# A change to a kernel

A Trainium2 kernel in raw Bass. Each change is traced through the code before it is run; then its result is given, and at the end why.

## The inputs

From the reference program:

~~~python
kernel_name = 'mk_xattn_ffn_d1_seqx_r2_7a6f9c'
~~~

The reference program's inputs, by name, type and shape:

~~~text
x: float32 [8, 1024, 512]
ctx_2048: float32 [8, 1601, 1024]
mask_BxS2_if0: int32 [8, 1601]
L0_xattn_W_in: float32 [512, 512]
L0_xattn_b_in: float32 [512]
L0_xattn_g_res: float32 [512]
L0_xattn_g_init: float32 [1024]
L0_ffn_Wq: float32 [512, 512]
L0_ffn_Wk: float32 [512, 512]
L0_ffn_Wv: float32 [512, 512]
L0_ffn_Wqa: float32 [512, 64]
L0_ffn_Wqb: float32 [64, 512]
L0_ffn_Wka: float32 [512, 64]
L0_ffn_Wkb: float32 [64, 512]
L0_ffn_Wg1a: float32 [512, 16]
L0_ffn_Wg1b: float32 [16, 512]
L0_ffn_bg1: float32 [512]
L0_ffn_Wg2a: float32 [512, 16]
L0_ffn_Wg2b: float32 [16, 512]
L0_ffn_bg2: float32 [512]
L0_ffn_We: float32 [512, 4]
L0_ffn_Wga: float32 [512, 64]
L0_ffn_Wgb: float32 [64, 512]
L0_ffn_norm_w: float32 [64]
L0_ffn_Wo: float32 [512, 512]
~~~

## The kernel

This version passes the check below. Parts that the changes do not touch are left out, as marked.

~~~python
import math
from contextlib import ExitStack
import concourse.bass as bass
from concourse import mybir
ALU = mybir.AluOpType
ACT = mybir.ActivationFunctionType
AX = mybir.AxisListType
F32 = mybir.dt.float32
BF16 = mybir.dt.bfloat16
I32 = mybir.dt.int32
F32R = mybir.dt.float32r
LOOP_FROM, UNROLL = 4, 2
P = 128
D = 512
KC = D // P
H, DK = 8, 64
PAIRS = H // 2
NE = 4
SLOTS = 1 + NE
LORA, GLR = 64, 16
LN_EPS = 1e-5
RMS_EPS = 1e-5
NORMALIZER = 16.0
# ... lines 24 to 30 stand in the diff
def xattn_ffn(nc, x, ctx_in, lens, w_in, b_in, g_res, g_init, wq, wk, wv, wqa, wqb, wka, wkb,
              wg1a, wg1b, bg1, wg2a, wg2b, bg2, we, wga, wgb, norm_w, wo, out):
    B, S, _ = x.shape
# ... lines 34 to 44 left out
    with stack:
        def sb(name, shape, dt=F32):
            return stack.enter_context(nc.sbuf_tensor(name, shape, dt))
        def sem(name):
            return stack.enter_context(nc.semaphore(name))
        pair_z, pair_o, pair_a, pair_r = (stack.enter_context(nc.psum_tensor(f"pair_{n}", [P, 2, D], F32)) for n in "zoar")
        bank = [half[:, j, :] for half, j in ((pair_z, 0), (pair_z, 1), (pair_o, 1), (pair_r, 1),
                                              (pair_o, 0), (pair_a, 0), (pair_a, 1), (pair_r, 0))]
        ident = sb("ident", [P, P])
# ... lines 54 to 60 stand in the diff
        row_no = sb("row_no", [P, 1])
        bias_rows = sb("bias_rows", [P, 1])
# ... lines 63 to 69 stand in the diff
        g_res_s = sb("g_res_s", [P, KC])
        b_in_s = sb("b_in_s", [P, D])
        g_init_s = sb("g_init_s", [P, D])
        norm_col = sb("norm_col", [P, 1])
# ... lines 74 to 78 left out
        xs = sb("xs", [P, 2, D])
# ... lines 80 to 88 left out
        idle = sb("idle", [P, 1])
# ... lines 90 to 101 stand in the diff
        x1 = sb("x1", [P, D])
        xn_hi = sb("xn_hi", [P, KC, P], F32R)
# ... lines 104 to 109 stand in the diff
        l_max = sb("l_max", [P, 1])
        l_sub = sb("l_sub", [P, NE])
# ... lines 112 to 118 left out
        fac = sb("fac", [P, 1])
        fac_q = sb("fac_q", [P, 1])
        onehot_t = sb("onehot_t", [NE, P], BF16)
        mask2 = sb("mask2", [P, 2, P])
        cum_mat1 = sb("cum_mat1", [P, P], F32R)
        cum_mat2 = sb("cum_mat2", [P, P], F32R)
        half_r = sb("half_r", [P, 2], F32R)
        z2_half = sb("z2_half", [P, 2, NE], F32R)
        q1 = sb("q1", [P, D])
        k1 = sb("k1", [P, D])
        q2 = sb("q2", [P, D])
        v = sb("v", [P, 2, D])
# ... lines 131 to 137 stand in the diff
        k2_sum = sb("k2_sum", [P, H])
        k2_rec = sb("k2_rec", [P, H])
        e1p = sb("e1p", [P, D])
        e1m = sb("e1m", [P, D])
        resid = e1m
        e2p = sb("e2p", [P, D])
        e2m = sb("e2m", [P, D])
# ... lines 145 to 147 left out
        kt2 = sb("kt2", [P, D])
        q1_t = sb("q1_t", [P, PAIRS, P])
        k1_t = k1[:, :].rearrange("p (a t) -> p a t", a=PAIRS)
        q2_t = sb("q2_t", [P, PAIRS, P])
        k2_t = k2_exp[:, :].rearrange("p (a t) -> p a t", a=PAIRS)
        att1 = sb("att1", [P, 2, PAIRS, P])
        state = sb("state", [P, PAIRS, SLOTS, DK])
        o = sb("o", [P, D])
# ... lines 156 to 164 stand in the diff
        w_up_rows = x1_late
# ... lines 166 to 172 left out
        offs = scratch[1][:, 0, 0:NCOL].rearrange("p (b c) -> p b c", b=B)
# ... lines 174 to 180 stand in the diff
        thr = scratch[2][:, 1, 0:TB + 1]
        col_no = scratch[2][:, 2, :]
        row_start = scratch[2][:, 3, 0:NT].rearrange("p (b t) -> p b t", b=B)
        before = scratch[3][:, 0, 0:NT].rearrange("p (b t) -> p b t", b=B)
# ... lines 185 to 193 left out
        s = {n: sem(n) for n in """
# ... lines 195 to 198 left out
            dep_made dep_copied dep_moved xb_made ctx_scaled resid_made w_made x1_made x1_stats x1_mean x1_var x1_rs
            xn_turned xn_hi_made xn_lo_made x1_moved
# ... lines 201 to 214 stand in the diff
        res_out = [sem(f"res_out{j}") for j in range(2)]
# ... lines 216 to 218 left out
        def at(eng, semaphore, tile):
            if isinstance(tile, int):
                if tile < 0:
                    return
                tile = min(tile, NT - 1)
            eng.wait_ge(semaphore, tile + 1)
        def summed(eng, tile, parts=2 * NE + 1):
            eng.wait_ge(s["o_sum"], (2 * NE + 1) * tile + parts)
        def heads(a):
            return a.rearrange("p (h d) -> p h d", h=H)
        def over_heads(col):
            return col.unsqueeze(2).to_broadcast([P, H, DK])
# ... lines 231 to 238 left out
        def live(tile):
            return not isinstance(tile, int) or 0 <= tile < NT
        block = stack.enter_context(nc.Block())
        @block.sync
        def _(sp):
            sp.wait_ge(s["consts_made"], 1)
            for b in range(B):
                sp.dma_start(lens_i[b * LCF:(b + 1) * LCF, :],
# ... lines 247 to 259 stand in the diff
            def load_ctx(t, par):
                at(sp, s["dep_made"], t - 2)
                at(sp, s["ctx_sq"], t - 2)
                row = sp.value_load(first_row[0:1, bass.ds(t, 1)], min_val=0, max_val=B * PLEN - P)
                sp.dma_start(ctx[:, par, :], ctx_rows[bass.ds(row, P), :]).then_inc(ctx_loaded[par], 16)
            load_x(0, 0)
# ... lines 266 to 271 stand in the diff
                    load_x(i + 1, 1 - u)
                if live(i):
                    at(sp, s["dep_copied"], i)
                    sp.dma_start(depool_last[:, :], depool[P - 1:P, :].unsqueeze(1).to_broadcast([1, P, D])).then_inc(s["dep_moved"], 16)
                if live(i - 2):
                    at(sp, s["res_made"], i - 2)
                    sp.dma_start(out_rows[bass.ds((i - 2) * P, P), :], x1_late[:, u, :]).then_inc(res_out[u], 16)
# ... lines 279 to 288 left out
        def _(pool):
            g = nc.gpsimd
            g.memset(lens_rows, 0)
# ... lines 292 to 298 stand in the diff
            g.memset(ident[:, :], 0.0)
            g.memset(cum_mat[:, :], 0.0)
            g.memset(half_z[:, :], 1.0 / NORMALIZER)
            g.memset(minus_half[:, :], -0.5)
# ... lines 303 to 310 stand in the diff
                   allow_small_or_imprecise_dtypes=True)
# ... lines 312 to 319 left out
            def then(ins):
                nonlocal done
                done += 1
                ins.then_inc(s["consts_selected"], 1)
                pool.wait_ge(s["consts_selected"], done)
# ... lines 325 to 336 left out
            then(g.affine_select(out=bias_rows[:, :], in_=bias_rows[:, :], compare_op=ALU.not_equal, fill=1.0,
                            base=-(96 + GLR), pattern=[[0, 1]], channel_multiplier=1))
# ... lines 339 to 344 stand in the diff
                if live(a):
# ... lines 346 to 349 left out
                    g.tensor_tensor(rs_a[:, :], var_a[:, :], minus_half[:, 0:2], ALU.pow).then_inc(s["a_rs"], 1)
# ... lines 351 to 356 left out
                if live(a):
# ... lines 358 to 361 left out
                    g.tensor_tensor(xs[:, pa, :], xs[:, pa, :], b_in_s[:, :], ALU.add).then_inc(s["xb_made"], 1)
                if live(b):
# ... lines 364 to 366 left out
                    g.tensor_copy(x1_late[:, pb, :], x1[:, :]).then_inc(s["x1_moved"], 1)
                if live(a):
                    at(pool, s["ctx_sq"], a)
                    g.tensor_tensor(ctx[:, pa, 0:D], ctx[:, pa, 0:D], g_init_s[:, :], ALU.mult).then_inc(s["ctx_scaled"], 1)
                if live(b):
                    for z, hi, lo in ((0, "l_hi1_made", "l_lo1_made"), (1, "l_hi2_made", "l_lo2_made")):
                        at(pool, s[hi], b)
# ... lines 374 to 385 stand in the diff
                    at(pool, s["kvd_made"], b - 2)
                    at(pool, s["k1_turned"], b - 1)
                    g.tensor_tensor(kt1[:, pb, :], k1[:, :], e1m[:, :], ALU.mult).then_inc(s["kt1_made"], 1)
                    at(pool, s["gt2_exped"], b)
# ... lines 390 to 395 stand in the diff
                    at(pool, s["x1_made"], a - 1)
                    at(pool, s["xb_made"], a)
                    g.tensor_tensor(resid[:, :], depool[:, :], xs[:, pa, :], ALU.add).then_inc(s["resid_made"], 1)
                    at(pool, s["x1_var"], a)
                    g.tensor_tensor(rs2[:, pa:pa + 1], var2[:, :], minus_half[:, 0:1], ALU.pow).then_inc(s["x1_rs"], 1)
# ... lines 401 to 407 left out
        def _(act):
# ... lines 409 to 427 left out
            for z, (src, bias) in enumerate(((wg1b, bg1), (wg2b, bg2))):
                for r0 in (64, 64 + GLR, 96):
                    sc.dma_start(w_z_rows[r0:r0 + GLR, z, :], src).then_inc(s["small_in"], 16)
                for r0 in (96 + GLR, 97 + GLR):
                    sc.dma_start(w_z_rows[r0:r0 + 1, z, :], bias.unsqueeze(0)).then_inc(s["small_in"], 16)
            act.wait_ge(s["small_in"], 16 * SMALL)
# ... lines 434 to 436 left out
            sc.copy(w_up_lo[64:P, 1, :], w_z_rows[64:P, 1, :]).then_inc(s["weights_rounded"], 1)
            for n, (stage, hi) in enumerate(zip(w_stage, (wq_hi, wk_hi, wv_hi))):
                for k in range(KC):
                    act.wait_ge(s["centred"], n * KC + k + 1)
                    sc.copy(hi[:, k, :], stage[k][:, :]).then_inc(s["weights_rounded"], 1)
# ... lines 442 to 447 stand in the diff
                if live(a):
                    moved(act, ctx_loaded, a, pa)
                    at(act, s["ctx_var"], a - 1)
                    at(act, s["o_turned"], a - 3)
# ... lines 452 to 457 stand in the diff
                    at(act, s["fac_made"], b - 1)
                    at(act, s["x1_rs"], b)
                    sc.activation(l_exp[:, :], l_sub[:, :], ACT.Exp, scale=rs2[:, pb:pb + 1], accum_out=l_sum[:, :]).then_inc(s["l_exp_made"], 1)
# ... lines 461 to 464 left out
                    sc.copy(up_hi[64:P, 2 * P:3 * P], bank[2][64:P, 2 * P:3 * P]).then_inc(s["up_hi_made"], 1)
# ... lines 466 to 469 left out
                                  bias=start_bias[:, bass.ds(a, 1)]).then_inc(s["carry_made"], 1)
# ... lines 471 to 476 stand in the diff
                    at(act, s["g_exp"], b)
                    sc.activation(sig[:, :], sig[:, :], ACT.Ln, bias=1.0).then_inc(s["g_ln"], 1)
                    at(act, s["g_ln"], b)
                    sc.activation(sig[:, :], sig[:, :], ACT.Exp, scale=-1.0).then_inc(s["sig_made"], 1)
                    at(act, s["z_neg"], b)
                    sc.activation(gate_l[:, :, :], gate_l[:, :, :], ACT.Exp).then_inc(s["z_exp"], 1)
                    at(act, s["z_exp"], b)
                    sc.activation(gate_l[:, :, :], gate_l[:, :, :], ACT.Ln, bias=1.0).then_inc(s["z_ln"], 1)
# ... lines 485 to 487 left out
                    sc.mul(k1[:, :], bank[3][:, :], rs2[:, pb:pb + 1]).then_inc(s["k1_copied"], 1)
                if live(a):
                    at(act, s["dist_pos"], a)
                    at(act, s["dep_made"], a - 1)
                    sc.activation(decay_w[:, :], dist_p[:, :], ACT.Exp, scale=LN_A).then_inc(s["decay_made"], 1)
                if live(b):
# ... lines 494 to 499 stand in the diff
                    sc.copy(gate_hi[:, 0, :], gate_l[:, 0, :]).then_inc(s["l_hi1_made"], 1)
                    sc.copy(gate_hi[:, 1, :], gate_l[:, 1, :]).then_inc(s["l_hi2_made"], 1)
                    at(act, s["k2_subbed"], b)
                    sc.activation(k2_exp[:, :], k2_exp[:, :], ACT.Exp).then_inc(s["k2_exped"], 1)
# ... lines 504 to 508 left out
                    sc.activation(e1m[:, :], bank[0][:, :], ACT.Exp, scale=-1.0).then_inc(s["gt1_exped"], 1)
# ... lines 510 to 512 left out
                    sc.activation(e2p[:, :], bank[1][:, :], ACT.Exp)
                    sc.activation(e2m[:, :], bank[1][:, :], ACT.Exp, scale=-1.0).then_inc(s["gt2_exped"], 1)
# ... lines 515 to 520 stand in the diff
                    at(act, s["kvd_made"], b - 2)
# ... lines 522 to 527 left out
                if live(b):
# ... lines 529 to 534 left out
                    for j in range(2):
                        last = sc.activation(dv[:, :, j, 1:SLOTS],
# ... lines 537 to 557 stand in the diff
                    turned = bank[1][:, :].rearrange("p (c t) -> p c t", c=KC)
                    sc.copy(xn_hi[:, :, :], turned).then_inc(s["xn_hi_made"], 1)
            run(act, step)
        @block.tensor
        def _(pe):
            te = nc.tensor
            mm = te.matmul
# ... lines 565 to 594 left out
            pe.wait_ge(s["g_scaled"], 1)
# ... lines 596 to 598 left out
            pe.wait_ge(s["g_scaled"], 2)
            def rows(j):
                return slice(DK * j, DK * j + DK)
            def turn(bk, src):
# ... lines 603 to 612 stand in the diff
                return mm(dst, x_lo[:, k, :], w_hi[:, k, :], start=False, stop=(k == KC - 1))
            def step(i, u):
                a, b, c = i, i - 1, i - 2
                pa, pb, pc = u, 1 - u, u
                def head_cols(pr, j):
                    return slice((2 * pr + j) * DK, (2 * pr + j + 1) * DK)
                def attention(kt, qt, first):
                    for pr in range(PAIRS):
                        for j in range(2):
                            last = mm(pair_a[:, j, pr * P:(pr + 1) * P], kt[rows(j), pr, :], qt[rows(j), pr, :],
                                      start=first and pr == 0, stop=not first, skip_group_check=True)
                    return last
# ... lines 625 to 645 left out
                def gates():
                    for which, (x_part, w_part) in enumerate(((up_hi, w_up_hi), (up_hi, w_up_lo), (up_lo, w_up_hi))):
                        last = mm(bank[2][:, :], x_part[0:LORA, P:2 * P], w_part[0:LORA, 1, :], start=(which == 0), stop=(which == 2))
                        if which < 2:
                            mm(bank[which][:, :], up_hi[64:98 + GLR, (1 + which) * P:(2 + which) * P], w_part[64:98 + GLR, 1, :],
                               start=True, stop=True)
# ... lines 652 to 667 stand in the diff
                    at(pe, s["k1_t_made"], c)
                if live(a):
                    moved(pe, x_in, a, pa)
                    at(pe, s["dep_copied"], a - 1)
                    turn(4, xs[:, pa]).then_inc(s["xhat_turned"], 1)
                    at(pe, s["tri_made"], a)
                    mm(bank[3][:, 0:P], ones_b[:, :], tri_bound[:, :], start=True, stop=True)
                    mm(bank[3][:, P:P + 1], tri_bound[:, :], ones_b[:, 0:1], start=True, stop=True).then_inc(s["cum_made"], 1)
                if live(c):
                    at(pe, s["a2_masked"], c)
                    attention(k1_t, q1_t, False).then_inc(s["a1_made"], 1)
# ... lines 679 to 684 stand in the diff
                    at(pe, s["x1_made"], b)
                    for k in range(KC):
                        if k == 2:
                            at(pe, s["onehot_made"], b)
                            te.transpose(bank[0][0:NE, 0:P], onehot[:, :], ident[:, :]).then_inc(s["hot_turned"], 1)
# ... lines 690 to 693 left out
                    gates().then_inc(s["z_made"], 1)
                    at(pe, s["a1_masked"], b - 1)
                    mm(bank[6][:, P:2 * P], onehot_t[:, :], onehot_t[:, :], start=True, stop=True).then_inc(s["same_made"], 1)
# ... lines 697 to 765 left out
                if live(c):
                    at(pe, s["dep_copied"], c + 2)
                    for k in range(KC):
                        for j in range(2):
# ... lines 770 to 780 stand in the diff
                    at(pe, s["kt1_made"], b)
# ... lines 782 to 805 stand in the diff
        def _(dve):
            ve = nc.vector
            n = 0
            def then(ins):
                nonlocal n
                n += 1
                ins.then_inc(s["prologue_step"], 1)
                dve.wait_ge(s["prologue_step"], n)
# ... lines 814 to 890 left out
            ve.tensor_tensor(low_lo[:, :, 0:2 * P], w_low, low_hi[:, :, 0:2 * P].bitcast(F32), ALU.subtract)
            then(ve.tensor_tensor(low_lo[:, :, 2 * P:2 * P + NE], we_s[:, :, :],
# ... lines 893 to 900 stand in the diff
            last.then_inc(s["g_scaled"], 1)
            dve.wait_ge(s["g_scaled"], 1)
# ... lines 903 to 906 left out
            for k in range(KC):
                last = ve.tensor_copy(w_in_hi[:, k, :], w_stage[1][k][:, :])
            then(last)
# ... lines 910 to 915 stand in the diff
                both = pair_a[:, :, :].rearrange("p j (a t) -> p j a t", a=PAIRS)
                def over_both(mask):
                    return mask.unsqueeze(1).unsqueeze(1).to_broadcast([P, 2, PAIRS, P])
                if live(a):
# ... lines 920 to 939 stand in the diff
                    ve.tensor_scalar(l_sub[:, :], logits, l_max[:, 0:1], None, ALU.subtract).then_inc(s["l_sub_made"], 1)
                    ve.scalar_tensor_tensor(l_rank[:, :], logits, l_max[:, 0:1], rank[:, :], ALU.is_equal,
                                            ALU.mult).then_inc(s["l_read"], 1)
                    at(dve, s["l_read"], b)
                    ve.tensor_reduce(l_best[:, :], l_rank[:, :], AX.X, ALU.max).then_inc(s["l_best_made"], 1)
# ... lines 945 to 947 left out
                if live(a):
                    moved(dve, x_in, a, pa)
                    ve.bn_stats(stat[:, :], xs[:, pa, :]).then_inc(s["x_stats"], 1)
# ... lines 951 to 983 left out
                if live(a):
                    at(dve, s["xhat_t_made"], a)
                    ve.tensor_tensor(xhat_lo[:, :, :], bank[4][:, :].rearrange("p (c t) -> p c t", c=KC),
                                     xhat_hi[:, :, :].bitcast(F32), ALU.subtract).then_inc(s["xhat_lo_made"], 1)
                if live(b):
                    at(dve, s["z_made"], b)
                    at(dve, s["silu_made"], b - 1)
                    ve.tensor_scalar(sig[:, :], bank[2][:, :], -1.0, 87.0, ALU.mult, ALU.min).then_inc(s["g_neg"], 1)
                    at(dve, s["dec_made"], b - 1)
                    ve.tensor_scalar(gate_l[:, :, :], pair_z[:, :, :], -1.0, 87.0, ALU.mult, ALU.min).then_inc(s["z_neg"], 1)
                    at(dve, s["same_made"], b)
# ... lines 995 to 1001 stand in the diff
                                     half_z[:, :].unsqueeze(2).to_broadcast([P, 2, NE]), ALU.mult)
                    ve.tensor_scalar(onehot_late[:, pb, :], l_rank[:, :], l_best[:, 0:1], None, ALU.is_equal)
# ... lines 1004 to 1006 left out
                if live(a):
                    at(dve, s["dist_made"], a)
                    at(dve, s["dep_made"], a - 1)
                    ve.tensor_scalar(dist_p[:, :], dist[:, :], 0.0, None, ALU.max).then_inc(s["dist_pos"], 1)
# ... lines 1011 to 1024 left out
                    ve.tensor_tensor(g_silu[:, pb, :], bank[2][:, :], sig[:, :], ALU.mult).then_inc(s["silu_made"], 1)
# ... lines 1026 to 1056 left out
                if live(c):
                    at(dve, s["o_base_made"], c)
                    summed(dve, c, 2 * NE)
# ... lines 1060 to 1072 stand in the diff
                    ve.tensor_reduce(o_ss[:, :], heads(o_sq[:, :]), AX.X, ALU.add).then_inc(s["o_summed"], 1)
                    at(dve, s["o_summed"], c)
# ... lines 1075 to 1085 stand in the diff
                    if not isinstance(a, int) or a > 0:
                        dve.wait_ge(s["dep_moved"], 16 * a)
                    ve.scalar_tensor_tensor(depool[:, :], depool_last[:, :], carry_w[:, 0:1], bank[4][:, :], ALU.mult,
                                            ALU.add).then_inc(s["dep_copied"], 1)
                if live(c):
                    at(dve, s["kv0_made"], c)
                    kept = state[:, 0:2, 1:SLOTS, :]
                    ve.tensor_tensor(kept, kept, bank[6][:, :].rearrange("p (a e d) -> p a e d", a=2, e=NE),
                                     ALU.add).then_inc(s["kv0_added"], 1)
                    at(dve, s["kv1_made"], c)
                    kept = state[:, 2:4, 1:SLOTS, :]
                    ve.tensor_tensor(kept, kept, bank[5][:, :].rearrange("p (a e d) -> p a e d", a=2, e=NE),
                                     ALU.add).then_inc(s["kv1_added"], 1)
                    at(dve, s["o_gated_made"], c)
                    at(dve, s["o_rs_made"], c)
                    at(dve, s["o_turned"], c - 1)
# ... lines 1102 to 1113 stand in the diff
                    ve.tensor_tensor(kept, kept, bank[4][:, 0:PAIRS * DK].rearrange("p (a d) -> p a d", a=PAIRS),
                                     ALU.add).then_inc(s["state_added"], 1)
                if live(a):
# ... lines 1117 to 1120 left out
                    ve.scalar_tensor_tensor(x1[:, :], bank[7][:, :], rs_a[:, 0:1], resid[:, :], ALU.mult,
                                            ALU.add).then_inc(s["x1_made"], 1)
                    at(dve, s["x1_made"], a)
                    ve.bn_stats(stat2[:, :], x1[:, :]).then_inc(s["x1_stats"], 1)
# ... lines 1125 to 1130 left out
                    ve.tensor_scalar(var2[:, :], mv2[:, 1:2], LN_EPS, None, ALU.add).then_inc(s["x1_var"], 1)
                if live(b):
                    at(dve, s["dec_exped"], b)
# ... lines 1134 to 1143 stand in the diff
                    ve.tensor_tensor(x1_late[:, pc, :], bank[2][:, :], x1_late[:, pc, :], ALU.add).then_inc(s["res_made"], 1)
# ... lines 1145 to 1163 left out
~~~

## The check

Each version is built for the chip and then run in the instruction-level simulator with its race detector on. The run must end, and the outputs must be finite and agree with the reference within bounds. A version can fail by a data race, a semaphore race, a deadlock, NaN or inf, wrong values, a read of memory that it has not written, or a refusal by the build. The simulator fills memory that was never written with NaN and refuses most reads of bytes that still belong to an earlier tile.

## Change 1, to the kernel above

~~~diff
--- before.py
+++ after.py
@@ -24,7 +24,7 @@
 SCALE = DK ** -0.5
 LOGP = -0.001
 B_COEF = math.exp(LOGP)
-WEIGHTS = 5 + 3 * KC
+WEIGHTS = 1 + 3 * KC
 SELECTED = 10
 SMALL = 6 + 5 + 4 + 2 * 5
 LN_A = math.log(-math.expm1(LOGP))
@@ -54,7 +54,6 @@
         triu = sb("triu", [P, P])
         triu_b = sb("triu_b", [P, P], BF16)
         ones_b = sb("ones_b", [P, P], BF16)
-        cum_mat = sb("cum_mat", [P, P])
         half_z = sb("half_z", [P, 2])
         rank = sb("rank", [P, NE])
         minus_half = sb("minus_half", [P, H])
@@ -63,7 +62,7 @@
         keep = sb("keep", [P, NT + UNROLL])
         wq_hi, wk_hi, wv_hi, w_in_hi = (sb(n, [P, KC, D], F32R) for n in ("wq_hi", "wk_hi", "wv_hi", "w_in_hi"))
         wq_lo, wk_lo, wv_lo, w_in_lo = (sb(n, [P, KC, D], F32R) for n in ("wq_lo", "wk_lo", "wv_lo", "w_in_lo"))
-        wo_s = sb("wo_s", [P, KC, D])
+        wo_hi, wo_lo = (sb(n, [P, KC, D], F32R) for n in ("wo_hi", "wo_lo"))
         low_hi, low_lo = (sb(n, [P, KC, 2 * P + NE], F32R) for n in ("low_hi", "low_lo"))
         we_s = sb("we_s", [P, KC, NE])
         w_up_hi, w_up_lo = (sb(n, [P, 2, D], F32R) for n in ("w_up_hi", "w_up_lo"))
@@ -90,12 +89,13 @@
         rs2 = sb("rs2", [P, 2])
         xhat_hi = sb("xhat_hi", [P, KC, P], F32R)
         xhat_lo = sb("xhat_lo", [P, KC, P], F32R)
+        o_t_hi, o_t_lo = xhat_hi, xhat_lo
         tri_bound = sb("tri_bound", [P, P], BF16)
-        dist = sb("dist", [P, P])
         decay_w = sb("decay_w", [P, P])
         dist_p = decay_w
         in_past = sb("in_past", [P, P])
         w_depool = decay_w
+        cum_mat = decay_w
         depool = sb("depool", [P, D])
         depool_last = sb("depool_last", [P, D])
         carry_w = sb("carry_w", [P, 1])
@@ -104,6 +104,7 @@
         xn_lo = sb("xn_lo", [P, KC, P], F32R)
         x1_late = sb("x1_late", [P, 2, D])
         low_tok = sb("low_tok", [P, 3 * P])
+        dist = low_tok[:, 0:P]
         up_hi = sb("up_hi", [P, 3 * P], F32R)
         up_lo = sb("up_lo", [P, 2 * P], F32R)
         lo_rows = sb("lo_rows", [P, 2])
@@ -131,7 +132,7 @@
         v_e = sb("v_e", [P, NE, D])
         gate_l = sb("gate_l", [P, 2, D])
         gate_hi, gate_lo = (sb(n, [P, 2, D], F32R) for n in ("gate_hi", "gate_lo"))
-        sig = sb("sig", [P, D])
+        sig = q2
         g_silu = sb("g_silu", [P, 2, D])
         k2_max = sb("k2_max", [P, H])
         k2_exp = sb("k2_exp", [P, D])
@@ -156,9 +157,8 @@
         o_ss = sb("o_ss", [P, H])
         o_var = sb("o_var", [P, H])
         o_rs = sb("o_rs", [P, H])
-        o_n = sb("o_n", [P, D])
+        o_n = q1
         o_sq = o_n
-        o_t = sb("o_t", [P, KC, P])
         ctx_bin = o_n[:, :].bitcast(BF16)
         ones, mean_of, mean_of_q = mask2[:, 0, :], mask2[:, 1, :], dist[:, :]
         lens_rows = in_past[:, :].bitcast(I32)
@@ -174,7 +174,8 @@
         ends = scratch[1][:, 1, 0:NCOL].rearrange("p (b c) -> p b c", b=B)
         wrapped = scratch[1][:, 2, 0:NCOL]
         hi_no = scratch[1][:, 3, 0:NCOL]
-        w_stage = [[sig, q2, q1, k1], [x1, e1p, e1m, e2p], [o, e2m, q1_t[:, :, :].rearrange("p a t -> p (a t)"), k2_exp]]
+        w_stage = [[depool, q2, q1, k1], [x1, e1p, e1m, e2p], [o, e2m, q1_t[:, :, :].rearrange("p a t -> p (a t)"), k2_exp]]
+        wo_rows = [xs[:, 1, :], depool_last[:, :], *(state[:, :, :, :].rearrange("p a s d -> p (a s d)")[:, j * D:(j + 1) * D] for j in range(2))]
         w_low = kt1[:, :, :].rearrange("p a n -> p (a n)").rearrange("p (c n) -> p c n", c=KC)
         w_in_rows = ctx[:, :, :].rearrange("p a n -> p (a n)").rearrange("p (c n) -> p c n", c=KC)
         lo_no = scratch[2][:, 0, 0:NCOL]
@@ -201,14 +202,14 @@
             low_made low_out low_turned low_copied l_max_made l_read l_sub_made l_best_made onehot_made hot_rs_made l_exp_made fac_made facq_made
             q1_made k1_made v_made q1_copied k1_copied v_copied
             k2_made q2_copied k2_maxed k2_subbed k2_exped k2_summed k2_reced
-            z_made z_neg z_exp z_ln l_made l_hi1_made l_hi2_made l_lo1_made l_lo2_made g_neg g_exp g_ln sig_made silu_made
+            wo_in wo_scaled wo_rounded wo_split zeroed z_made z_neg z_exp z_ln l_made l_hi1_made l_hi2_made l_lo1_made l_lo2_made g_neg g_exp g_ln sig_made silu_made
             hot_turned hot_t_made same_made same_used
             gt1_made gt2_made dec_made gt1_exped gt2_exped dec_exped dec_kept
             qt1_made qt2_made k2d_made kt1_made kt2_made
             q1_turned k1_turned q2_turned k2_turned up_hi_made q1_t_made k1_t_made q2_t_made k2_t_made
             a1_made a2_made a1_masked a2_masked state_first o_base_made o_half_made o_made o_sum o_sq_made kv0_made kv1_made kvd_made kv0_added kv1_added
             state_added state_made o_summed o_var_made o_rs_made o_gated_made o_n_made
-            o_turned o_t_made y_made res_made
+            o_turned o_hi_made o_t_made y_made res_made
             """.split()}
         x_in = [sem(f"x_in{j}") for j in range(2)]
         ctx_loaded = [sem(f"ctx_loaded{j}") for j in range(2)]
@@ -247,13 +248,14 @@
                              lens[b, 0:LCF * P].rearrange("(c k) -> c k", k=P)).then_inc(s["lens_in"], 16)
             sp.dma_start(lens_i[B * LCF:NCOL, 0:TAIL], lens[:, LCF * P:PLEN]).then_inc(s["lens_in"], 16)
             sp.dma_start(w_in_rows, w_in.rearrange("(c p) n -> p c n", p=P)).then_inc(s["weights_in"], 16)
-            wo_by_head = wo.rearrange("(a m j d) n -> m j d a n", a=2, m=2, j=2)
-            for m in range(2):
-                for j in range(2):
-                    sp.dma_start(wo_s[m * DK:(m + 1) * DK, 2 * j:2 * j + 2, :], wo_by_head[m, j]).then_inc(s["weights_in"], 16)
             for stage, src in zip(w_stage, (wq, wk, wv)):
                 for k in range(KC):
                     sp.dma_start(stage[k][:, :], src[k * P:(k + 1) * P, :]).then_inc(s["weights_in"], 16)
+            wo_by_head = wo.rearrange("(a m j d) n -> m j d a n", a=2, m=2, j=2)
+            for j in range(2):
+                for a in range(2):
+                    for m in range(2):
+                        sp.dma_start(wo_rows[2 * j + a][m * DK:(m + 1) * DK], wo_by_head[m, j][:, a, :]).then_inc(s["wo_in"], 16)
             def load_x(t, par):
                 at(sp, s["resid_made"], t - 2)
                 sp.dma_start(xs[:, par, :], x_rows[bass.ds(t * P, P), :]).then_inc(x_in[par], 16)
@@ -266,6 +268,7 @@
             sp.wait_ge(s["tables_ready"], 1)
             sp.wait_ge(s["w_in_turned"], 1)
             load_ctx(0, 0)
+            sp.wait_ge(s["zeroed"], 1)
             def step(i, u):
                 if not isinstance(i, int) or i + 1 < NT:
                     load_ctx(i + 1, 1 - u)
@@ -292,7 +295,7 @@
             g.memset(ones, 1.0)
             g.memset(w_up_rows[:, :, :], 0.0)
             g.memset(w_z_rows[:, :, :], 0.0)
-            g.memset(low_tok[:, :], 0.0)
+            g.memset(low_tok[:, P:3 * P], 0.0)
             g.memset(ones_b[:, :], 1.0)
             g.memset(mean_of, 1.0 / D)
             g.memset(mean_of_q, SCALE / D)
@@ -303,8 +306,6 @@
             g.memset(bias_rows[:, :], 0.0)
             g.memset(keep[:, :], 1.0)
             g.memset(w_low[:, :, :], 0.0)
-            g.memset(state[:, :, :, :], 0.0)
-            g.memset(depool_last[:, :], 0.0)
             g.iota(row_no[:, :], pattern=[[0, 1]], base=1, channel_multiplier=1,
                    allow_small_or_imprecise_dtypes=True)
             g.iota(rank[:, :], pattern=[[-1, NE]], base=NE, channel_multiplier=0,
@@ -339,6 +340,16 @@
             then(g.affine_select(out=bias_rows[:, :], in_=bias_rows[:, :], compare_op=ALU.not_equal, fill=1.0,
                             base=-(97 + GLR), pattern=[[0, 1]], channel_multiplier=1))
             then(g.memset(keep[:, 0:NT].rearrange("p (b t) -> p b t", t=TB)[:, :, 0:1], 0.0))
+            pool.wait_ge(s["small_in"], 16 * SMALL)
+            for k in range(KC):
+                pool.wait_ge(s["wo_in"], 16 * 2 * KC)
+                g.tensor_scalar(wo_rows[k], wo_rows[k], norm_col[:, 0:1], 0.0, ALU.mult, ALU.add).then_inc(s["wo_scaled"], 1)
+            for k in range(KC):
+                pool.wait_ge(s["wo_rounded"], k + 1)
+                g.tensor_tensor(wo_lo[:, k, :], wo_rows[k], wo_hi[:, k, :].bitcast(F32), ALU.subtract).then_inc(s["wo_split"], 1)
+            pool.wait_ge(s["wo_split"], KC)
+            g.memset(state[:, :, :, :], 0.0)
+            g.memset(depool_last[:, :], 0.0).then_inc(s["zeroed"], 1)
             def step(i, u):
                 a, b, c = i, i - 1, i - 2
                 pa, pb, pc = u, 1 - u, u
@@ -374,12 +385,6 @@
                         at(pool, s["dec_made"], b - 1)
                         g.tensor_tensor(gate_lo[:, z, :], gate_l[:, z, :], gate_hi[:, z, :].bitcast(F32),
                                         ALU.subtract).then_inc(s[lo], 1)
-                if live(c):
-                    at(pool, s["o_sq_made"], c)
-                    at(pool, s["silu_made"], c)
-                    g.tensor_tensor(o[:, :], o[:, :], g_silu[:, pc, :], ALU.mult).then_inc(s["o_gated_made"], 1)
-                    at(pool, s["o_var_made"], c)
-                    g.tensor_tensor(o_rs[:, :], o_var[:, :], minus_half[:, :], ALU.pow).then_inc(s["o_rs_made"], 1)
                 if live(b):
                     at(pool, s["gt1_exped"], b)
                     at(pool, s["k1_copied"], b)
@@ -390,6 +395,12 @@
                     at(pool, s["k2_exped"], b)
                     at(pool, s["kt2_made"], b - 1)
                     g.tensor_tensor(e2m[:, :], k2_exp[:, :], e2m[:, :], ALU.mult).then_inc(s["k2d_made"], 1)
+                if live(c):
+                    at(pool, s["o_sq_made"], c)
+                    at(pool, s["silu_made"], c)
+                    g.tensor_tensor(o[:, :], o[:, :], g_silu[:, pc, :], ALU.mult).then_inc(s["o_gated_made"], 1)
+                    at(pool, s["o_var_made"], c)
+                    g.tensor_tensor(o_rs[:, :], o_var[:, :], minus_half[:, :], ALU.pow).then_inc(s["o_rs_made"], 1)
                 if live(a):
                     at(pool, s["dep_copied"], a)
                     at(pool, s["kt1_made"], a - 1)
@@ -442,6 +453,9 @@
             act.wait_ge(s["centred"], 3 * KC + 1)
             sc.copy(low_hi[:, :, 0:2 * P], w_low)
             sc.copy(low_hi[:, :, 2 * P:2 * P + NE], we_s[:, :, :]).then_inc(s["weights_rounded"], 1)
+            for k in range(KC):
+                act.wait_ge(s["wo_scaled"], k + 1)
+                sc.copy(wo_hi[:, k, :], wo_rows[k]).then_inc(s["wo_rounded"], 1)
             def step(i, u):
                 a, b, c = i, i - 1, i - 2
                 pa, pb, pc = u, 1 - u, u
@@ -452,6 +466,7 @@
                     sc.activation(ctx_bin, ctx[:, pa, :], ACT.Square, accum_out=ctx_ss[:, :]).then_inc(s["ctx_sq"], 1)
                     at(act, s["xhat_turned"], a)
                     at(act, s["w_made"], a - 1)
+                    at(act, s["y_made"], a - 3)
                     sc.copy(xhat_hi[:, :, :], bank[4][:, :].rearrange("p (c t) -> p c t", c=KC)).then_inc(s["xhat_t_made"], 1)
                 if live(b):
                     at(act, s["l_sub_made"], b)
@@ -471,6 +486,7 @@
                 if live(b):
                     at(act, s["q1_made"], b)
                     at(act, s["qt1_made"], b - 1)
+                    at(act, s["o_turned"], b - 2)
                     sc.mul(q1[:, :], bank[7][:, :], rs2[:, pb:pb + 1]).then_inc(s["q1_copied"], 1)
                     at(act, s["g_neg"], b)
                     sc.activation(sig[:, :], sig[:, :], ACT.Exp).then_inc(s["g_exp"], 1)
@@ -494,6 +510,7 @@
                     at(act, s["k2_made"], b)
                     at(act, s["facq_made"], b)
                     at(act, s["qt2_made"], b - 1)
+                    at(act, s["silu_made"], b)
                     sc.mul(q2[:, :], bank[6][:, :], fac_q[:, 0:1]).then_inc(s["q2_copied"], 1)
                     at(act, s["l_made"], b)
                     at(act, s["dec_made"], b - 1)
@@ -515,6 +532,7 @@
                 if live(c):
                     summed(act, c)
                     at(act, s["o_turned"], c - 1)
+                    at(act, s["qt1_made"], b)
                     sc.activation(o_sq[:, :], o[:, :], ACT.Square).then_inc(s["o_sq_made"], 1)
                 if live(b):
                     at(act, s["v_made"], b)
@@ -537,21 +555,21 @@
                                       bank[2][:, 8:8 + 2 * PAIRS * NE].rearrange("p (a j s) -> p a j s", a=PAIRS, j=2)[:, :, j, :],
                                       ACT.Exp)
                     last.then_inc(s["dec_exped"], 1)
-                if live(c):
-                    at(act, s["o_turned"], c)
-                    at(act, s["y_made"], c - 1)
-                    sc.copy(o_t[:, :, :], bank[6][:, :].rearrange("p (c t) -> p c t", c=KC)).then_inc(s["o_t_made"], 1)
-                if live(b):
-                    at(act, s["q1_turned"], b)
+                    at(act, s["q2_turned"], b)
                     at(act, s["o_made"], b - 1)
-                    sc.copy(q1_t[:, :, :], bank[3][:, :].rearrange("p (a t) -> p a t", a=PAIRS)).then_inc(s["q1_t_made"], 1)
-                    at(act, s["k1_turned"], b)
-                    sc.copy(k1_t, bank[4][:, :].rearrange("p (a t) -> p a t", a=PAIRS)).then_inc(s["k1_t_made"], 1)
-                    at(act, s["q2_turned"], b)
                     sc.copy(q2_t[:, :, :], bank[5][:, :].rearrange("p (a t) -> p a t", a=PAIRS)).then_inc(s["q2_t_made"], 1)
                     at(act, s["k2_turned"], b)
                     at(act, s["a2_made"], b - 1)
                     sc.copy(k2_t, bank[0][:, :].rearrange("p (a t) -> p a t", a=PAIRS)).then_inc(s["k2_t_made"], 1)
+                    at(act, s["q1_turned"], b)
+                    sc.copy(q1_t[:, :, :], bank[3][:, :].rearrange("p (a t) -> p a t", a=PAIRS)).then_inc(s["q1_t_made"], 1)
+                if live(c):
+                    at(act, s["o_turned"], c)
+                    at(act, s["w_made"], a)
+                    sc.copy(o_t_hi[:, :, :], bank[7][:, :].rearrange("p (c t) -> p c t", c=KC)).then_inc(s["o_hi_made"], 1)
+                if live(b):
+                    at(act, s["k1_turned"], b)
+                    sc.copy(k1_t, bank[4][:, :].rearrange("p (a t) -> p a t", a=PAIRS)).then_inc(s["k1_t_made"], 1)
                 if live(a):
                     at(act, s["xn_turned"], a)
                     at(act, s["v_made"], a - 1)
@@ -603,10 +621,6 @@
                 for k in range(KC):
                     last = te.transpose(bank[bk][:, k * P:(k + 1) * P], src[:, k * P:(k + 1) * P], ident[:, :])
                 return last
-            def product(bk, lhs_t, w):
-                for k in range(KC):
-                    last = mm(bank[bk][:, :], lhs_t[:, k, :], w[:, k, :], start=(k == 0), stop=(k == KC - 1))
-                return last
             def times(dst, x_hi, x_lo, w_hi, w_lo, k):
                 mm(dst, x_hi[:, k, :], w_hi[:, k, :], start=(k == 0), stop=False)
                 mm(dst, x_hi[:, k, :], w_lo[:, k, :], start=False, stop=False)
@@ -652,16 +666,10 @@
                     return last
                 def keys(k):
                     return times(bank[3][:, :], xn_hi, xn_lo, wk_hi, wk_lo, k)
-                if live(c):
-                    at(pe, s["q2_t_made"], c)
-                    at(pe, s["k2_t_made"], c)
-                    at(pe, s["o_t_made"], c - 1)
-                    attention(k2_t, q2_t, True).then_inc(s["a2_made"], 1)
                 if live(b):
                     at(pe, s["xn_lo_made"], b)
-                    at(pe, s["res_made"], b - 2)
                     for k in range(KC):
-                        last = times(bank[2][:, 0:2 * P + NE], xn_hi, xn_lo, low_hi, low_lo, k)
+                        last = times(bank[1][:, 0:2 * P + NE], xn_hi, xn_lo, low_hi, low_lo, k)
                     last.then_inc(s["low_made"], 1)
                 if live(c):
                     at(pe, s["q1_t_made"], c)
@@ -679,6 +687,7 @@
                 if live(b):
                     at(pe, s["low_out"], b)
                     at(pe, s["l_read"], b)
+                    at(pe, s["res_made"], b - 2)
                     for h in range(3):
                         last = te.transpose(bank[2][:, h * P:(h + 1) * P], low_tok[:, h * P:(h + 1) * P], ident[:, :])
                     last.then_inc(s["low_turned"], 1)
@@ -770,11 +779,13 @@
                             last = mm(bank[4][rows(j), k * DK:(k + 1) * DK], kt1[:, pc, head_cols(k, j)],
                                       v[:, pc, head_cols(k, j)], start=True, stop=True)
                     last.then_inc(s["kvd_made"], 1)
-                if live(c):
-                    at(pe, s["o_n_made"], c)
-                    at(pe, s["kv0_added"], c)
-                    turn(6, o_n).then_inc(s["o_turned"], 1)
-                if live(b):
+                if live(b):
+                    at(pe, s["qt2_made"], b)
+                    at(pe, s["kv1_added"], b - 1)
+                    turn(5, e2p).then_inc(s["q2_turned"], 1)
+                    at(pe, s["kt2_made"], b)
+                    at(pe, s["gt1_exped"], b)
+                    turn(0, kt2).then_inc(s["k2_turned"], 1)
                     at(pe, s["qt1_made"], b)
                     at(pe, s["v_copied"], b)
                     turn(3, e1p).then_inc(s["q1_turned"], 1)
@@ -782,24 +793,29 @@
                     at(pe, s["state_added"], b - 1)
                     at(pe, s["dep_copied"], b + 1)
                     turn(4, kt1[:, pb]).then_inc(s["k1_turned"], 1)
-                    at(pe, s["qt2_made"], b)
-                    at(pe, s["kv1_added"], b - 1)
-                    turn(5, e2p).then_inc(s["q2_turned"], 1)
-                    at(pe, s["kt2_made"], b)
-                    at(pe, s["gt1_exped"], b)
-                    turn(0, kt2).then_inc(s["k2_turned"], 1)
-                if live(c):
-                    at(pe, s["o_t_made"], c)
-                    at(pe, s["dec_exped"], c + 1)
-                    for k in range(2):
-                        mm(bank[2][:, :], o_t[:, k, :], wo_s[:, k, :], start=(k == 0), stop=False)
+                if live(c):
+                    at(pe, s["o_n_made"], c)
+                    at(pe, s["x1_made"], c + 2)
+                    turn(7, o_n).then_inc(s["o_turned"], 1)
                 if live(a):
                     at(pe, s["x1_made"], a)
                     at(pe, s["gt2_exped"], a - 1)
                     turn(1, x1).then_inc(s["xn_turned"], 1)
-                if live(c):
-                    for k in range(2, KC):
-                        last = mm(bank[2][:, :], o_t[:, k, :], wo_s[:, k, :], start=False, stop=(k == KC - 1))
+                if live(b):
+                    at(pe, s["q2_t_made"], b)
+                    at(pe, s["k2_t_made"], b)
+                    at(pe, s["kv0_added"], b - 1)
+                    attention(k2_t, q2_t, True).then_inc(s["a2_made"], 1)
+                if live(c):
+                    at(pe, s["o_hi_made"], c)
+                    at(pe, s["dec_exped"], c + 1)
+                    pe.wait_ge(s["wo_split"], KC)
+                    for k in range(KC):
+                        mm(bank[2][:, :], o_t_hi[:, k, :], wo_hi[:, k, :], start=(k == 0), stop=False)
+                        mm(bank[2][:, :], o_t_hi[:, k, :], wo_lo[:, k, :], start=False, stop=False)
+                    at(pe, s["o_t_made"], c)
+                    for k in range(KC):
+                        last = mm(bank[2][:, :], o_t_lo[:, k, :], wo_hi[:, k, :], start=False, stop=(k == KC - 1))
                     last.then_inc(s["y_made"], 1)
             run(pe, step)
         @block.vector
@@ -893,8 +909,6 @@
                                   low_hi[:, :, 2 * P:2 * P + NE].bitcast(F32), ALU.subtract))
             dve.wait_ge(s["small_in"], 16 * SMALL)
             ve.tensor_scalar(g_init_s[:, :], g_init_s[:, :], B_COEF, None, ALU.mult)
-            dve.wait_ge(s["weights_in"], 16 * WEIGHTS)
-            then(ve.tensor_scalar(wo_s[:, :, :], wo_s[:, :, :], norm_col[:, 0:1], None, ALU.mult))
             dve.wait_ge(s["w_in_turned"], 1)
             for k in range(KC):
                 last = ve.tensor_scalar(w_stage[1][k][:, :], bank[4 + k][:, :], g_res_s[:, k:k + 1], None, ALU.mult)
@@ -910,6 +924,7 @@
             for k in range(KC):
                 last = ve.tensor_tensor(w_in_lo[:, k, :], w_stage[1][k][:, :], w_in_hi[:, k, :].bitcast(F32), ALU.subtract)
             last.then_inc(s["g_scaled"], 1)
+            dve.wait_ge(s["zeroed"], 1)
             def step(i, u):
                 a, b, c = i, i - 1, i - 2
                 pa, pb, pc = u, 1 - u, u
@@ -920,20 +935,17 @@
                     at(dve, s["cum_made"], a - 1)
                     ve.tensor_scalar(tri_bound[:, :], triu_b[:, :], bound[:, bass.ds(a, 1)], None,
                                      ALU.mult).then_inc(s["tri_made"], 1)
-                if live(c):
-                    at(dve, s["a2_made"], c)
-                    ve.tensor_tensor(both, both, over_both(mask2[:, pc, :]), ALU.mult).then_inc(s["a2_masked"], 1)
                 if live(b):
                     at(dve, s["low_made"], b)
                     at(dve, s["low_turned"], b - 1)
                     at(dve, s["x1_rs"], b)
-                    ve.tensor_scalar(low_tok[:, 0:192], bank[2][:, 0:192], rs2[:, pb:pb + 1], None, ALU.mult)
+                    ve.tensor_scalar(low_tok[:, 0:192], bank[1][:, 0:192], rs2[:, pb:pb + 1], None, ALU.mult)
                     for z in range(2):
                         last = ve.tensor_scalar(low_tok[:, 192 + P * z:240 + P * z].rearrange("p (n r) -> p n r", r=GLR),
                                                 bank[2][:, 192 + 32 * z:208 + 32 * z].unsqueeze(1).to_broadcast([P, 3, GLR]),
                                                 rs2[:, pb:pb + 1], None, ALU.mult)
                     last.then_inc(s["low_out"], 1)
-                    logits = bank[2][:, 2 * P:2 * P + NE]
+                    logits = bank[1][:, 2 * P:2 * P + NE]
                     ve.tensor_reduce(l_max[:, :], logits, AX.X, ALU.max).then_inc(s["l_max_made"], 1)
                     at(dve, s["l_max_made"], b)
                     at(dve, s["l_exp_made"], b - 1)
@@ -995,7 +1007,7 @@
                     at(dve, s["a2_masked"], b - 2)
                     at(dve, s["gt2_made"], b - 1)
                     ve.tensor_tensor(mask2[:, pb, :], bank[6][:, P:2 * P], triu[:, :], ALU.mult)
-                    ve.tensor_tensor(cum_mat2[:, :], bank[6][:, P:2 * P], cum_mat[:, :], ALU.mult).then_inc(s["same_used"], 1)
+                    ve.tensor_tensor(cum_mat2[:, :], bank[6][:, P:2 * P], cum_mat1[:, :].bitcast(F32), ALU.mult).then_inc(s["same_used"], 1)
                     at(dve, s["dec_made"], b - 1)
                     at(dve, s["onehot_made"], b)
                     ve.tensor_tensor(z2_half[:, :, :], onehot[:, :].unsqueeze(1).to_broadcast([P, 2, NE]),
@@ -1060,13 +1072,14 @@
                     halves = o[:, :].rearrange("p (j x) -> p j x", j=2)
                     ve.tensor_tensor(halves, halves, pair_o[:, :, 0:PAIRS * DK], ALU.add).then_inc(s["o_sum"], 1)
                 if live(b):
+                    at(dve, s["k2_exped"], b)
+                    ve.tensor_reduce(k2_sum[:, :], heads(k2_exp[:, :]), AX.X, ALU.add).then_inc(s["k2_summed"], 1)
+                    at(dve, s["k2_summed"], b)
+                    at(dve, s["kt2_made"], b - 1)
+                    ve.reciprocal(k2_rec[:, :], k2_sum[:, :]).then_inc(s["k2_reced"], 1)
                     at(dve, s["gt1_exped"], b)
                     at(dve, s["q1_copied"], b)
                     ve.tensor_tensor(e1p[:, :], q1[:, :], e1p[:, :], ALU.mult).then_inc(s["qt1_made"], 1)
-                    at(dve, s["gt2_exped"], b)
-                    at(dve, s["q2_copied"], b)
-                    at(dve, s["q2_turned"], b - 1)
-                    ve.tensor_tensor(e2p[:, :], q2[:, :], e2p[:, :], ALU.mult).then_inc(s["qt2_made"], 1)
                 if live(c):
                     at(dve, s["o_sq_made"], c)
                     at(dve, s["o_var_made"], c - 1)
@@ -1075,11 +1088,15 @@
                     at(dve, s["o_rs_made"], c - 1)
                     ve.tensor_scalar(o_var[:, :], o_ss[:, :], 1.0 / DK, LN_EPS, ALU.mult, ALU.add).then_inc(s["o_var_made"], 1)
                 if live(b):
-                    at(dve, s["k2_exped"], b)
-                    ve.tensor_reduce(k2_sum[:, :], heads(k2_exp[:, :]), AX.X, ALU.add).then_inc(s["k2_summed"], 1)
-                    at(dve, s["k2_summed"], b)
-                    at(dve, s["kt2_made"], b - 1)
-                    ve.reciprocal(k2_rec[:, :], k2_sum[:, :]).then_inc(s["k2_reced"], 1)
+                    at(dve, s["gt2_exped"], b)
+                    at(dve, s["q2_copied"], b)
+                    at(dve, s["q2_turned"], b - 1)
+                    ve.tensor_tensor(e2p[:, :], q2[:, :], e2p[:, :], ALU.mult).then_inc(s["qt2_made"], 1)
+                    at(dve, s["k2d_made"], b)
+                    at(dve, s["k2_reced"], b)
+                    at(dve, s["kv1_made"], b - 1)
+                    ve.scalar_tensor_tensor(heads(kt2[:, :]), heads(e2m[:, :]), fac[:, 0:1], over_heads(k2_rec[:, :]),
+                                            ALU.mult, ALU.mult).then_inc(s["kt2_made"], 1)
                 if live(a):
                     at(dve, s["dep_made"], a)
                     at(dve, s["resid_made"], a - 1)
@@ -1102,12 +1119,6 @@
                     at(dve, s["o_summed"], c)
                     ve.tensor_tensor(heads(o_n[:, :]), heads(o[:, :]), over_heads(o_rs[:, :]),
                                      ALU.mult).then_inc(s["o_n_made"], 1)
-                if live(b):
-                    at(dve, s["k2d_made"], b)
-                    at(dve, s["k2_reced"], b)
-                    at(dve, s["kv1_made"], b - 1)
-                    ve.scalar_tensor_tensor(heads(kt2[:, :]), heads(e2m[:, :]), fac[:, 0:1], over_heads(k2_rec[:, :]),
-                                            ALU.mult, ALU.mult).then_inc(s["kt2_made"], 1)
                 if live(c):
                     at(dve, s["kvd_made"], c)
                     kept = state[:, :, 0, :]
@@ -1134,10 +1145,17 @@
                     at(dve, s["state_first"], b - 2)
                     ve.tensor_scalar(dec_first[:, pb, :, :], dec[:, pb, 0, :, :], keep[:, bass.ds(b, 1)], None,
                                      ALU.mult).then_inc(s["dec_kept"], 1)
+                if live(c):
+                    at(dve, s["o_hi_made"], c)
+                    ve.tensor_tensor(o_t_lo[:, :, :], bank[7][:, :].rearrange("p (c t) -> p c t", c=KC),
+                                     o_t_hi[:, :, :].bitcast(F32), ALU.subtract).then_inc(s["o_t_made"], 1)
                 if live(a):
                     at(dve, s["xn_hi_made"], a)
                     ve.tensor_tensor(xn_lo[:, :, :], bank[1][:, :].rearrange("p (c t) -> p c t", c=KC),
                                      xn_hi[:, :, :].bitcast(F32), ALU.subtract).then_inc(s["xn_lo_made"], 1)
+                if live(b):
+                    at(dve, s["a2_made"], b)
+                    ve.tensor_tensor(both, both, over_both(mask2[:, pb, :]), ALU.mult).then_inc(s["a2_masked"], 1)
                 if live(c):
                     at(dve, s["y_made"], c)
                     at(dve, s["x1_moved"], c)
~~~

### Trace

1. The hunks in diff order.
 - `WEIGHTS` goes from 5+3·KC to 1+3·KC.
 - `cum_mat`, `dist`, `sig`, `o_n` and `o_t` lose their own buffers. They become `decay_w`, `low_tok[:, 0:P]`, `q2`, `q1` and `xhat_hi/xhat_lo`.
 - `wo_s` becomes `wo_hi/wo_lo`. `w_stage[0][0]` becomes `depool`, and `wo_rows` stages in `xs[:,1]`, `depool_last` and `state`.
 - Semaphores `wo_in wo_scaled wo_rounded wo_split zeroed o_hi_made` are new.
 - SP loads `wo` with 8 DMAs and waits `zeroed`.
 - Pool scales and splits `wo`, then zeroes `state` and `depool_last`. In the loop its `o_gated`/`o_rs` block moves later.
 - ACT rounds `wo`, gains waits on `y_made`, `o_turned`, `silu_made` and `qt1_made`, and reorders the q/k/o copies.
 - PE drops `product`, sends the `low` product to `bank[1]`, moves `res_made` down, moves the second attention from `c` to `b`, turns `o_n` into bank 7 and makes the output product three-part.
 - DVE drops the `wo_s` scaling, waits `zeroed`, reads `bank[1]` for the low columns, takes `cum_mat1`, reorders, adds `o_t_lo` and moves `a2_masked` to `b`.

2. Weight counts. `weights_in` receives one `w_in` DMA and 12 stage DMAs, which is 13 = 1+3·4. `wo_in` receives 2·2·2 = 8 DMAs, and Pool waits `16 * 2 * KC` = 128 = 8·16. Both counts agree, and the Trainium skill asks for the full count of 16 per DMA before data is taken as landed.

3. Does the `wo` staging collide with the loop? `xs[:,1]` is next written by `load_x(1)` inside SP's step, after `sp.wait_ge(s["zeroed"], 1)`. `zeroed` follows `pool.wait_ge(s["wo_split"], KC)`, which follows all four ACT roundings through `wo_rounded`. Row index `2*j+a` matches the old `2 * j:2 * j + 2`. DVE also waits `zeroed` before it touches `state`. PE waits `wo_split` before its first use of `wo_hi/wo_lo`. No Pool operand is in PSUM. This part closes.

4. `o_n = q1`. In step i, ACT writes `q1(b)` after `o_turned, b - 2`, which is the previous step's `c`. The reader `qt1(b)` finishes before `at(act, s["qt1_made"], b)` admits `o_sq(c)` into the buffer. DVE's `o_n` follows `o_summed`, and PE's turn follows `o_n_made`. At i=2: q1(1), qt1(1), o_sq(0), o_n(0), o_turned(0). At i=3, `q1(2)` waits `o_turned` ≥ 1. Ordered.

5. `sig = q2`. `g_neg(b)` is written on DVE after `silu_made b-1`, and the last reader of `q2`, `qt2(b-1)`, is an earlier DVE instruction, covered by DVE's own wait on `x1_made` later in that step. `q2(b)` is then admitted by `at(act, s["silu_made"], b)`. The chain alternates without overlap.

6. `o_t_hi/o_t_lo` over `xhat`. The copy waits `w_made, a`, after which `xhat(a)` is no longer needed. The next `xhat_hi` waits `y_made, a - 3`: at step i+1 that is tile i-2, the previous step's `c`. `xhat_lo` follows through `xhat_t_made`. The output product waits `o_hi_made` and then `o_t_made`. This alias is covered.

7. Bank 7 for `o_n` and banks 5/6 for attention. `turn(7, o_n)` waits `x1_made, c + 2`, the DVE reader of bank 7 for tile a. Both later readers are awaited by the product on PE before the next step's `q1`. The second attention waits `q2_t_made`, `k2_t_made` and `kv0_added b-1`; the turn into bank 5 waited `kv1_added b-1`. The mask it meets is `mask2[:, pb, :]`, written in the same step. In the next step `a2_masked, c` names the same tile.

8. Can the reorder deadlock? DVE's `kt2` waits `k2d_made(b)`. Pool now does that before `o_gated`, and its waits are on earlier ACT exponentials and on `kt2_made` of the preceding step. ACT's `o_sq` waits `qt1_made(b)`, which DVE issues before it waits `o_sq_made`. PE's q2/k2 turns need `qt2`/`kt2`, both ahead of x1 on DVE. PE's `turn(7)` needs `x1_made(a)`, whose printed DVE predecessors do not need `o_turned(c)`. ACT's q1_t copy precedes its `o_turned` wait, as PE's turns do. No cycle appears in the printed lines.

9. Bank 1 for the low product. PE writes `times(bank[1][:, 0:2 * P + NE], ...)` after `xn_lo_made, b`, whose DVE op read bank 1 last, after `xn_hi_made`. The gates overwrite bank 1 only after `low_out` and `l_read`. The write is safe, so the question is whether every reader moved with it.

10. The readers on DVE. `low_tok[:, 0:192], bank[1][:, 0:192]` moved, and `logits = bank[1][:, 2 * P:2 * P + NE]` moved. Between them an unchanged context line remains: `bank[2][:, 192 + 32 * z:208 + 32 * z].unsqueeze(1).to_broadcast([P, 3, GLR])`. For z=0 it reads bank 2 columns 192..207, and for z=1 columns 224..239. The low-rank gate activations are now in those columns of bank 1. `bank[2]` is `(pair_o, 1)` and `bank[1]` is `(pair_z, 1)`, so they are different banks.

11. What bank 2 holds there. For i≥3 the last full-width writer is the preceding step's output product `mm(bank[2][:, :], ...)`, already consumed by `res_made`. So `low_tok` 192..239 and 320..367 receive output-projection columns times `rs2`. At i=2 it holds older contents of bank 2, from the preceding step's gates or other uses. At i=1 (b=0) it holds whatever the prologue left; those PE lines (565 to 598) are left out. If nothing wrote bank 2, the read would meet unwritten NaN. Prologue banks 4 to 7 are visibly used for `w_in`, and the use of bank 2 is not printed.

12. Is this stale read also a race? The preceding PE output write is ordered by `y_made` before `res_made` on DVE itself. The next printed PE write to bank 2, the transposes, waits `low_out, b` and `res_made, b - 2`. ACT's dec exponentials on bank 2 were awaited by DVE through `dec_exped` in the preceding step. The read is ordered, only of the wrong bank.

13. Does the wrong value matter? The `low_tok` columns are transposed into `up_hi` rows 64 and up, multiplied by `w_z` into banks 0 and 1, and become both decay gates through `gate_l`. Gates of every tile are then functions of unrelated numbers, far outside rounding. Clamping at 87 and the Exp/Ln chain tend to keep them finite.

14. Remaining aliases. `cum_mat1[:, :].bitcast(F32)` replaces `cum_mat` after the prologue; its writer is left out. `dist` shares `low_tok[:, 0:P]`, and the memset now spares that part, which holds `mean_of_q`. The wait that admits the loop's `dist` writer is in omitted lines.

15. Weighing. The mismatch between PE's bank 1 and the remaining bank 2 read is certain on every schedule and happens for each tile. Since the read is ordered, the forecast is finite wrong outputs. The lesser alternative is an unwritten or NaN read at b=0, if the omitted prologue never fills bank 2.

Verdict before the run: it gives wrong values (chance of passing: 3 in 100).

### Result

The version failed with a data race.

~~~text
RaceCondition: Single-core race (core 0)
WRITE(q1) without proper synchronization with prior op READ(q1) which is DVE instruction #69, but this WRITE is only synchronized with DVE instructions through #66.
Prior Instruction I-3161 : DVE TensorTensor wait:S[weights_rounded]>=4 out=[dt.float32r@wq_lo_set+1024:[[2048, 128], [1, 512]]] in=[dt.float32@q1_set:[[512, 128], [1, 512]], dt.float32@wq_hi_set+1024:[[2048, 128], [1, 512]]] op=AluOpType.subtract 
Current Instruction I-730 : ACT Activation wait:S[ctx_loaded0]>=16 out=[dt.bfloat16@q1_set:[[1024, 128], [1, 1024]], dt.float32@ctx_ss_set:[[1, 128], [1, 1]]] in=[dt.float32@ctx_set:[[2048, 128], [1, 1024]], 0, 1, 0] func=ActivationFunctionType.Square  update:S[ctx_sq]++1
~~~

## Trying a fix

The message sets ACT's `Square`, I-730, writing `q1` against DVE's subtract, I-3161, whose operands are the third chunks of `wq_lo` and `wq_hi` and `q1`. That read is DVE instruction 69; the write is ordered only after DVE instructions through 66. The store goes to `ctx_bin`, a view of `o_n`. `o_n = q1` put it on `w_stage[0][2]`, and at tile 0 `o_turned, a - 3` waits for nothing. Step 4 missed this third user. A repair must hold ACT before the loop until DVE has left the stages. The second `g_scaled` increment, after `w_in_lo`, marks that; `zeroed` does not cover DVE's split reads. Separately, step 10's missed reader still takes gate columns from `bank[2]`, while PE writes them to `bank[1]`; it moves too.

~~~diff
--- before.py
+++ after.py
@@ -457,4 +457,5 @@
                 act.wait_ge(s["wo_scaled"], k + 1)
                 sc.copy(wo_hi[:, k, :], wo_rows[k]).then_inc(s["wo_rounded"], 1)
+            act.wait_ge(s["g_scaled"], 2)
             def step(i, u):
                 a, b, c = i, i - 1, i - 2
@@ -943,5 +944,5 @@
                     for z in range(2):
                         last = ve.tensor_scalar(low_tok[:, 192 + P * z:240 + P * z].rearrange("p (n r) -> p n r", r=GLR),
-                                                bank[2][:, 192 + 32 * z:208 + 32 * z].unsqueeze(1).to_broadcast([P, 3, GLR]),
+                                                bank[1][:, 192 + 32 * z:208 + 32 * z].unsqueeze(1).to_broadcast([P, 3, GLR]),
                                                 rs2[:, pb:pb + 1], None, ALU.mult)
                     last.then_inc(s["low_out"], 1)
~~~

The second `g_scaled` increment comes after every DVE read of the staged weights, and DVE waits for `zeroed` only after it, so the new ACT wait should close the race without a visible cycle. The `bank[1]` read precedes `low_out`, which guards the later gate writes. The risk lies in left-out lines: a prologue user of `xs`, or the writer of `dist` over `low_tok`, might show a second race. A pass is somewhat more likely than not. Chance of passing: 70 in 100.

The patched version failed with a data race.

~~~text
RaceCondition: Single-core race (core 0)
WRITE(q1) without proper synchronization with prior op WRITE(q1) which is Activation instruction #53, but this WRITE is only synchronized with Activation instructions through #52.
Prior Instruction I-742 : ACT Activation wait:S[ctx_var]>=1 out=[dt.bfloat16@q1_set:[[1024, 128], [1, 1024]], dt.float32@ctx_ss_set:[[1, 128], [1, 1]]] in=[dt.float32@ctx_set+1024:[[2048, 128], [1, 1024]], 0, 1, 0] func=ActivationFunctionType.Square  update:S[ctx_sq]++1
Current Instruction I-756 : ACT Activation wait:S[q1_made]>=1 out=[dt.float32@q1_set:[[512, 128], [1, 512]]] in=[dt.float32@pair_r_set:[[1024, 128], [1, 512]], 0, dt.float32@rs2_set:[[2, 128], [1, 1]], 0] func=ActivationFunctionType.Identity  update:S[q1_copied]++1
~~~

### A second try, on top of the first

The prologue race is gone, and one it hid now shows; the first patch fell short. Both instructions named are on ACT: I-742, the `Square` of context tile 1, is Activation instruction 53 and writes `q1` through `ctx_bin`; I-756, `sc.mul(q1...)` of tile 0, writes the same bytes but is synchronized only through instruction 52. ACT's program order does not satisfy the detector for two writes. `o_n = q1` set this off: no printed wait before the `mul` in that step counts `ctx_sq` for tile `a`, and `o_turned, b - 2` is negative there. The `mul` must wait for `ctx_sq` of `a`, which also serves later steps. Other ACT writes of `q1` follow through `qt1_made`, `o_turned` or `ctx_var`; `q2` and the `xhat` pair have waits of this kind.

~~~diff
--- before.py
+++ after.py
@@ -489,4 +489,5 @@
                     at(act, s["qt1_made"], b - 1)
                     at(act, s["o_turned"], b - 2)
+                    at(act, s["ctx_sq"], a)
                     sc.mul(q1[:, :], bank[7][:, :], rs2[:, pb:pb + 1]).then_inc(s["q1_copied"], 1)
                     at(act, s["g_neg"], b)
~~~

`ctx_sq` rises once per tile, so waiting for tile `a` covers instruction 53 before I-756. ACT issued that `Square` earlier in the same step, so the wait cannot deadlock, and past the last tile `at` clamps the count. What remains is a further alias hazard behind this one, most likely `dist` within `low_tok`, whose writer is left out, or a numeric slip. The printed chains for the other aliases close, so a pass is favoured. Chance of passing: 74 in 100.

The patched version passed the check.

The pass confirms the patched version under this check; it was not run on a chip. The patch cures both races. No run here showed a chip landing the two ACT writes of the second race out of order. Waiting for `g_scaled` 2 covers more than the staged `wq` read: it also holds ACT's first trip until DVE's `w_in_lo` work is done. The first try's "before the loop" is one place for that wait, not the only one. The same wait could stand just before the `Square` in a peeled first step; that was not run. No run tested the `bank[1]` line alone.

## Why change 1 failed

The deciding rule comes from the messages: a write must be synchronised with an earlier read of the same bytes on another engine, and also, outside PE, with an earlier write of them on its own engine. Before the change `o_n` was a separate buffer, which kept the throwaway output off both the staged weights and the query. The gate columns follow a plainer rule: a reader must name the bank that its producer fills.

The Trainium skill calls unsynchronised access by two engines to one memory a real hazard. On a chip DVE could therefore compute `wq_lo` from `Square` results in place of the staged weights, though that was not run.

The trace in hindsight. Step 4 went wrong. It took `q1(b)`, `qt1(b)`, `o_sq(c)`, the `o_n` write and PE's turn as all the uses of the shared buffer, and ended "Ordered". It assumed that only the names `q1`, `o_n` and `o_sq` reach those bytes.

Step 1 omitted `ctx_bin`, although its line stands in the diff's context beneath `o_sq = o_n`. The `sc.activation(ctx_bin, ...)` line and `[depool, q2, q1, k1]` are printed as well. Step 3 tested only the new `wo_rows` staging against the loop, never the old `w_stage` entry. Setting the first trip's Square against the prologue's users of `q1`, and the second trip's Square against `sc.mul(q1...)` in the same step, would have pointed to both missing waits, although DVE's `wq_lo` subtraction itself is in lines left out.

Steps 9 to 13 found a further, real fault: the low product went to bank 1 while one read stayed on `bank[2]`. The patched version reads `bank[1]` there. The wrong values forecast from it were not seen, as the first race stopped the check. Step 15 and the verdict, which forecast finite wrong values, therefore rested on an incomplete race check.

To carry over. When a change merges two buffers, list every alias of both, including throwaway outputs and prologue staging. Check the first loop trip's write against the prologue's last read on another engine, and check each pair of writes to the same bytes on one engine other than PE for a wait or an explicit drain that orders them, directly or through another engine.
